# Thinning the TensorE semaphore waits in the pipelined graph-convolution tokeniser

A Trainium2 kernel in raw Bass, reviewed for correctness before it was run.

## The reference

~~~python
import numpy as np
import jax
import jax.numpy as jnp
def _softmax(x, axis=-1):
    return jax.nn.softmax(x, axis=axis)
def _gelu(x):
    return jax.nn.gelu(x, approximate=True)
def _silu(x):
    return jax.nn.silu(x)
def _sigmoid(x):
    return jax.nn.sigmoid(x)
def _layernorm(x, axis=-1, eps=1e-05):
    m = jnp.mean(x, axis=axis, keepdims=True)
    v = jnp.var(x, axis=axis, keepdims=True)
    return (x - m) / jnp.sqrt(v + eps)
def _scatter_add(tgt, idx, src, axis=0):
    return tgt.at[idx].add(src)
def _segment_sum(src, seg, n):
    return jax.ops.segment_sum(src, seg, n)
kernel_name = 'mk_early_fusion_d1_tok_img256_r4_139581'
def setup_inputs(seed: int=0):
    np.random.seed(seed)
    _w = jnp.asarray
    def _rec_inputs():
        import jax
        import jax.numpy as jnp
        _rk = jax.random.key(seed)
        x = -0.000798584 + 1.00089 * jax.random.normal(jax.random.fold_in(_rk, 1), (64, 64, 75, 3), jnp.float32)
        txt = 0.0043597 + 0.112233 * jax.random.normal(jax.random.fold_in(_rk, 2), (64, 32, 64), jnp.float32)
        return (x, txt)
    x, txt = _rec_inputs()
    def _L0_tok_setup():
        import jax, jax.numpy as jnp
        import numpy as np
        EPS = 1e-05
        B, T, V = (32, 64, 75)
        DIMS = [3, 128, 128, 64]
        def _layer(x, A, W, b, g, be, m, v, relu):
            x = jnp.einsum('btvc,co->btvo', x, W)
            x = jnp.einsum('uv,btvo->btuo', A, x)
            x = x + b
            x = (x - m) * (g * jax.lax.rsqrt(v + EPS)) + be
            if relu:
                x = jax.nn.relu(x)
            return x
        key = jax.random.key(seed)
        ks = jax.random.split(key, 32)
        inp = {'x': jax.random.normal(ks[0], (B, T, V, DIMS[0]), dtype=jnp.float32), 'A': jax.random.uniform(ks[1], (V, V), dtype=jnp.float32) / V}
        ki = 2
        for i in range(3):
            cin, cout = (DIMS[i], DIMS[i + 1])
            bound = float(np.sqrt(6.0 / (cin + cout)))
            inp[f'W{i}'] = jax.random.uniform(ks[ki], (cin, cout), minval=-bound, maxval=bound, dtype=jnp.float32)
            ki += 1
            inp[f'b{i}'] = jnp.zeros((cout,), dtype=jnp.float32)
            inp[f'g{i}'] = jnp.ones((cout,), dtype=jnp.float32)
            inp[f'be{i}'] = jnp.zeros((cout,), dtype=jnp.float32)
            inp[f'm{i}'] = 0.1 * jax.random.normal(ks[ki], (cout,), dtype=jnp.float32)
            ki += 1
            inp[f'v{i}'] = jax.random.uniform(ks[ki], (cout,), minval=0.5, maxval=1.5, dtype=jnp.float32)
            ki += 1
        return inp
    _L0_tok_all = _L0_tok_setup()
    _L0_tok_in = {k: v for k, v in _L0_tok_all.items() if k in ('A', 'W0', 'b0', 'g0', 'be0', 'm0', 'v0', 'W1', 'b1', 'g1', 'be1', 'm1', 'v1', 'W2', 'b2', 'g2', 'be2', 'm2', 'v2')}
    del _L0_tok_all
    def _L0_attn_setup():
        import jax, jax.numpy as jnp
        import numpy as np
        key = jax.random.key(seed)
        ks = jax.random.split(key, 4)
        B, S, D = (4, 1024, 64)
        x = jax.random.normal(ks[0], (B, S, D), dtype=jnp.float32)
        Wq = jax.random.normal(ks[1], (D, D), dtype=jnp.float32) * 0.02
        Wk = jax.random.normal(ks[2], (D, D), dtype=jnp.float32) * 0.02
        Wv = jax.random.normal(ks[3], (D, D), dtype=jnp.float32) * 0.02
        bq = jnp.zeros((D,), dtype=jnp.float32)
        bk = jnp.zeros((D,), dtype=jnp.float32)
        bv = jnp.zeros((D,), dtype=jnp.float32)
        return {'x': x, 'Wq': Wq, 'bq': bq, 'Wk': Wk, 'bk': bk, 'Wv': Wv, 'bv': bv}
    _L0_attn_all = _L0_attn_setup()
    _L0_attn_in = {k: v for k, v in _L0_attn_all.items() if k in ('Wq', 'bq', 'Wk', 'bk', 'Wv', 'bv')}
    del _L0_attn_all
    def _L0_ffn_setup():
        import jax, jax.numpy as jnp
        import numpy as np
        C = 64
        EPS = 1e-05
        N_ITERS = 30
        def _layernorm(x, w, bias):
            mu = jnp.mean(x, axis=-1, keepdims=True)
            var = jnp.mean(jnp.square(x - mu), axis=-1, keepdims=True)
            return (x - mu) * jax.lax.rsqrt(var + EPS) * w + bias
        key = jax.random.key(seed)
        kx, kw, kb, klw, klb = jax.random.split(key, 5)
        x = jax.random.normal(kx, (8, 512, C), dtype=jnp.float32)
        bound = 1.0 / np.sqrt(C)
        W = jax.random.uniform(kw, (C, C), minval=-bound, maxval=bound, dtype=jnp.float32)
        b = jax.random.uniform(kb, (C,), minval=-bound, maxval=bound, dtype=jnp.float32)
        ln_w = jnp.ones((C,), dtype=jnp.float32)
        ln_b = jnp.zeros((C,), dtype=jnp.float32)
        return {'x': x, 'ln_w': ln_w, 'ln_b': ln_b, 'W': W, 'b': b}
    _L0_ffn_all = _L0_ffn_setup()
    _L0_ffn_in = {k: v for k, v in _L0_ffn_all.items() if k in ('ln_w', 'ln_b', 'W', 'b')}
    del _L0_ffn_all
    return {'x': x, 'txt': txt, 'L0_tok_A': _L0_tok_in['A'], 'L0_tok_W0': _L0_tok_in['W0'], 'L0_tok_b0': _L0_tok_in['b0'], 'L0_tok_g0': _L0_tok_in['g0'], 'L0_tok_be0': _L0_tok_in['be0'], 'L0_tok_m0': _L0_tok_in['m0'], 'L0_tok_v0': _L0_tok_in['v0'], 'L0_tok_W1': _L0_tok_in['W1'], 'L0_tok_b1': _L0_tok_in['b1'], 'L0_tok_g1': _L0_tok_in['g1'], 'L0_tok_be1': _L0_tok_in['be1'], 'L0_tok_m1': _L0_tok_in['m1'], 'L0_tok_v1': _L0_tok_in['v1'], 'L0_tok_W2': _L0_tok_in['W2'], 'L0_tok_b2': _L0_tok_in['b2'], 'L0_tok_g2': _L0_tok_in['g2'], 'L0_tok_be2': _L0_tok_in['be2'], 'L0_tok_m2': _L0_tok_in['m2'], 'L0_tok_v2': _L0_tok_in['v2'], 'L0_attn_Wq': _L0_attn_in['Wq'], 'L0_attn_bq': _L0_attn_in['bq'], 'L0_attn_Wk': _L0_attn_in['Wk'], 'L0_attn_bk': _L0_attn_in['bk'], 'L0_attn_Wv': _L0_attn_in['Wv'], 'L0_attn_bv': _L0_attn_in['bv'], 'L0_ffn_ln_w': _L0_ffn_in['ln_w'], 'L0_ffn_ln_b': _L0_ffn_in['ln_b'], 'L0_ffn_W': _L0_ffn_in['W'], 'L0_ffn_b': _L0_ffn_in['b']}
def reference(x, txt, L0_tok_A, L0_tok_W0, L0_tok_b0, L0_tok_g0, L0_tok_be0, L0_tok_m0, L0_tok_v0, L0_tok_W1, L0_tok_b1, L0_tok_g1, L0_tok_be1, L0_tok_m1, L0_tok_v1, L0_tok_W2, L0_tok_b2, L0_tok_g2, L0_tok_be2, L0_tok_m2, L0_tok_v2, L0_attn_Wq, L0_attn_bq, L0_attn_Wk, L0_attn_bk, L0_attn_Wv, L0_attn_bv, L0_ffn_ln_w, L0_ffn_ln_b, L0_ffn_W, L0_ffn_b):
    import jax
    import jax.numpy as jnp
    def _L0_tok_ref(x, A, W0, b0, g0, be0, m0, v0, W1, b1, g1, be1, m1, v1, W2, b2, g2, be2, m2, v2):
        import jax, jax.numpy as jnp
        import numpy as np
        EPS = 1e-05
        B, T, V = (32, 64, 75)
        DIMS = [3, 128, 128, 64]
        def _layer(x, A, W, b, g, be, m, v, relu):
            x = jnp.einsum('btvc,co->btvo', x, W)
            x = jnp.einsum('uv,btvo->btuo', A, x)
            x = x + b
            x = (x - m) * (g * jax.lax.rsqrt(v + EPS)) + be
            if relu:
                x = jax.nn.relu(x)
            return x
        x = _layer(x, A, W0, b0, g0, be0, m0, v0, relu=True)
        x = _layer(x, A, W1, b1, g1, be1, m1, v1, relu=True)
        x = _layer(x, A, W2, b2, g2, be2, m2, v2, relu=False)
        return x.mean(axis=2)
    def _L0_attn_ref(x, Wq, bq, Wk, bk, Wv, bv):
        import jax, jax.numpy as jnp
        import numpy as np
        Q = jnp.einsum('bsd,de->bse', x, Wq) + bq
        K = jnp.einsum('bsd,de,->bse'.replace(',->', '->'), x, Wk) + bk
        V = jnp.einsum('bsd,de->bse', x, Wv) + bv
        scale = 1.0 / jnp.sqrt(jnp.asarray(Q.shape[-1], dtype=jnp.float32))
        scores = jnp.einsum('bqd,bkd->bqk', Q, K) * scale
        weights = jax.nn.softmax(scores, axis=-1)
        return jnp.einsum('bqk,bkd->bqd', weights, V)
    def _L0_ffn_ref(x, ln_w, ln_b, W, b):
        import jax, jax.numpy as jnp
        import numpy as np
        C = 64
        EPS = 1e-05
        N_ITERS = 30
        def _layernorm(x, w, bias):
            mu = jnp.mean(x, axis=-1, keepdims=True)
            var = jnp.mean(jnp.square(x - mu), axis=-1, keepdims=True)
            return (x - mu) * jax.lax.rsqrt(var + EPS) * w + bias
        def step(h, _):
            h = h + 0.01 * jnp.tanh(h)
            h = h * jax.nn.sigmoid(h)
            h = _layernorm(h, ln_w, ln_b)
            h = jnp.einsum('bsc,dc->bsd', h, W) + b
            return (h, None)
        x, _ = jax.lax.scan(step, x, None, length=N_ITERS)
        return x
    h = _L0_tok_ref(x, L0_tok_A, L0_tok_W0, L0_tok_b0, L0_tok_g0, L0_tok_be0, L0_tok_m0, L0_tok_v0, L0_tok_W1, L0_tok_b1, L0_tok_g1, L0_tok_be1, L0_tok_m1, L0_tok_v1, L0_tok_W2, L0_tok_b2, L0_tok_g2, L0_tok_be2, L0_tok_m2, L0_tok_v2)
    h = jnp.concatenate([h, txt], axis=1)
    h = h + _L0_attn_ref(_layernorm(h, axis=-1), L0_attn_Wq, L0_attn_bq, L0_attn_Wk, L0_attn_bk, L0_attn_Wv, L0_attn_bv)
    h = h + _L0_ffn_ref(_layernorm(h, axis=-1), L0_ffn_ln_w, L0_ffn_ln_b, L0_ffn_W, L0_ffn_b)
    return h
_drawn_inputs = setup_inputs
def setup_inputs(seed=0):
    import zlib
    import numpy as np
    out = dict(_drawn_inputs(seed))
    spreads = {'L0_tok_b0': (0.0, 0.1),
     'L0_tok_g0': (1.0, 0.2),
     'L0_tok_be0': (0.0, 0.1),
     'L0_tok_b1': (0.0, 0.1),
     'L0_tok_g1': (1.0, 0.2),
     'L0_tok_be1': (0.0, 0.1),
     'L0_tok_b2': (0.0, 0.1),
     'L0_tok_g2': (1.0, 0.2),
     'L0_tok_be2': (0.0, 0.1),
     'L0_attn_bq': (0.0, 0.472),
     'L0_attn_bk': (0.0, 2.0),
     'L0_attn_bv': (0.0, 0.1),
     'L0_ffn_ln_w': (1.0, 0.2),
     'L0_ffn_ln_b': (0.0, 0.1)}
    factors = {'L0_tok_A': 8.0, 'L0_attn_Wq': 5.698}
    for name, (base, spread) in spreads.items():
        noise = np.random.default_rng([zlib.crc32(name.encode()), seed]).standard_normal(out[name].shape)
        drawn = base * np.exp(spread * noise) if base else spread * noise
        out[name] = jnp.asarray(drawn.astype(out[name].dtype))
    for name, factor in factors.items():
        out[name] = (out[name] * factor).astype(out[name].dtype)
    return out
~~~

## The kernel before

This version passed the check below.

Parts that the change does not touch are left out, as marked.

~~~python
from contextlib import ExitStack
import numpy as np
import concourse.bass as bass
from concourse import mybir
F32 = mybir.dt.float32
F16 = mybir.dt.float16
BF16 = mybir.dt.bfloat16
I32 = mybir.dt.int32
ALU = mybir.AluOpType
ACT = mybir.ActivationFunctionType
AX_X = mybir.AxisListType.X
RMAX = bass.bass_isa.ReduceOp.max
P = 128
B, T, V, CIN = 64, 64, 75, 3
FRAMES = B * T
C = 128
D = 64
TXT = 32
S = T + TXT
EPS = 1e-5
QUART = 4
GF = 5
GV = GF * V
PAIRS = QUART // 2
HALF = 64
CHUNKS = 6
GP = CHUNKS * HALF
HC = CHUNKS // 2 * C
GROUPS = 205
QF = GROUPS * GF
QROWS = QF * V
ZF = 41
ZK = GROUPS // ZF
ZN = ZK * QUART
ITERS = 30
FCH = 6
FR = B * S // P // FCH
FW = FR * D
def chunk_frames(t):
    return t * HALF // V, (min((t + 1) * HALF, GV) - 1) // V
SPAN = [(chunk_frames(t)[0], (chunk_frames(t)[1] - chunk_frames(t)[0] + 1) * V) for t in range(CHUNKS)]
BAND0 = [sum(w for f, w in SPAN[:t]) for t in range(CHUNKS)]
BANDW = sum(w for f, w in SPAN)
def band_pieces():
    out = []
    for t in range(CHUNKS):
        r = 0
        while r < HALF and t * HALF + r < GV:
            f, v = divmod(t * HALF + r, V)
            n = min(V - v, HALF - r)
# ... lines 51 to 53 left out
def build(nc, x_v, txt, AT, A, W0T, W1, W2, par01, par1, par2, weights, out):
    zs = nc.dram_tensor("z_rows", [GROUPS, 2, 2, CIN, PAIRS * HC], F16, kind="Internal").ap()
    h2_dram = nc.dram_tensor("h2_rows", [B * S, D], F32, kind="Internal").ap()
    ctx = ExitStack()
    def sb(name, shape, dt=F32):
        return ctx.enter_context(nc.sbuf_tensor(name, shape, dt))
    def sem(name):
        return ctx.enter_context(nc.semaphore(name))
    with ctx:
        ps = ctx.enter_context(nc.psum_tensor("ps", [P, 8, 512], F32))
# ... lines 64 to 94 left out
        z_stored = [(sem(f"z_stored_by_sync{k}"), sem(f"z_stored_by_pool{k}")) for k in range(ZK)]
        zst_loaded = [sem(f"z_static_loaded{i}") for i in range(2)]
        with nc.sbuf_tensor("zp", [P, ZK, 2, 2, PAIRS * HC], F16) as zp:
            setup(nc, ps, x_v, AT, A, W0T, W1, W2, par01, par1, par2, zs, zp, zst, z_stored, zst_loaded,
                  AThi, ATlo, abar, W0K, W1hi, W1lo, W1s, negb1, W2s, b2row, ident, w4, w_clear)
            tokenise(nc, ps, zs, zst, z_stored, zst_loaded, pooledT, AThi, ATlo, abar, W0K, W1hi, W1lo, W1s, negb1, load_last)
        fuse(nc, ps, pooledT, h2_dram, W2s, b2row, ident, w4, wcol, wrow, wfT, h, w_loaded, txt_loaded, out)
ZSTORES = 2
def fetch(eng, zs, zst, zst_loaded, it, par):
    src = zs[bass.ds(it, 1)].rearrange("one h w c e -> h (one w c) e")
    for half in range(2):
        eng.dma_start(zst[HALF * half:HALF * half + 4 * CIN, par],
                      src[half].rearrange("(one r) e -> one r e", one=1).to_broadcast([2, 2 * CIN, PAIRS * HC])
                      ).then_inc(zst_loaded[par], 16)
def setup(nc, ps, x_v, AT, A, W0T, W1, W2, par01, par1, par2, zs, zp, zst, z_stored, zst_loaded,
          AThi, ATlo, abar, W0K, W1hi, W1lo, W1s, negb1, W2s, b2row, ident, w4, w_clear):
    with ExitStack() as ctx:
        def sb(name, shape, dt=F32):
            return ctx.enter_context(nc.sbuf_tensor(name, shape, dt))
        def sem(name):
            return ctx.enter_context(nc.semaphore(name))
        XW = QUART * GF * CIN * ZF
        ZP = CIN * ZF
# ... lines 118 to 144 left out
        BANKS = 7
# ... lines 146 to 174 left out
        NPAR = 7
# ... lines 176 to 186 left out
        with nc.Block() as block:
# ... lines 188 to 197 left out
            def _(sp):
# ... lines 199 to 204 left out
                for k in range(ZK):
                    store_z(sp, z_stored[k][0], k, (0, 1), False)
                    if k < 2:
                        for stored in z_stored[0]:
                            sp.wait_ge(stored, ZSTORES * 16)
                        fetch(sp, zs, zst, zst_loaded, k, k)
            @block.scalar
            def _(act):
# ... lines 213 to 344 left out
                v_.tensor_copy(sz[:], sc[:, 5:6]).then_inc(sz_ready, 1)
                dve.wait_ge(sz_ready, 1)
                v_.reciprocal(sc[:, 12:13], sc[:, 5:6]).then_inc(w_scaled, 1)
                dve.wait_ge(w_scaled, 1)
                def z_low(k):
                    dve.wait_ge(zhi_done, k + 1)
                    v_.scalar_tensor_tensor(low(k), whole(k), sz[0:ZP, :], high(k),
                                            ALU.mult, ALU.subtract).then_inc(zlo_done, 1)
                link(v_.tensor_tensor(sc[:, 12:13], sc[:, 12:13], sc[:, 6:7], ALU.mult))
                link(v_.tensor_tensor(sc[:, 13:14], sc[:, 4:5], sc[:, 6:7], ALU.mult))
                link(v_.tensor_tensor(sc[:, 13:14], sc[:, 13:14], sc[:, 7:8], ALU.mult))
                link(v_.reciprocal(sc[:, 14:15], sc[:, 13:14]))
                link(v_.tensor_scalar(w0[:], w0[:], sc[:, 12:13], None, ALU.mult))
                dve.wait_ge(const_ready, 1)
                v_.tensor_tensor(b2row[:], ps[:, BANKS, D:2 * D], b2r[:], ALU.add)
                z_low(0)
                link(v_.tensor_copy(part[:, 0, :], w0[:]))
                link(v_.tensor_tensor(part[:, 1, :], w0[:], part[:, 0, :], ALU.subtract))
                link(v_.tensor_tensor(bc[:, 0:1], bc[:, 0:1], sc[:, 6:7], ALU.mult))
                for i in range(3):
                    link(v_.tensor_copy(bpart[:, i:i + 1], bc[:, 0:1]))
                    link(v_.tensor_tensor(bc[:, 0:1], bc[:, 0:1], bpart[:, i:i + 1], ALU.subtract))
                for i, src in enumerate((part[:, 0, :], part[:, 0, :], part[:, 1, :], part[:, 1, :], bpart[:])):
                    v_.tensor_copy(stack[:].rearrange("p (h r) -> p h r", h=2)[:, :, 3 * i:3 * i + 3],
                                   src.rearrange("p (one r) -> p one r", one=1).to_broadcast([P, 2, 3])).then_inc(stack_ready, 1)
                z_low(1)
                dve.wait_ge(hi_made, 1)
                v_.scalar_tensor_tensor(ATlo[:], band[:], sc[:, 4:5], AThi[:], ALU.mult, ALU.subtract)
                dve.wait_ge(hi_made, 2)
                v_.scalar_tensor_tensor(W1lo[:], w1[:], sc[:, 7:8], W1hi[:], ALU.mult, ALU.subtract)
                v_.tensor_scalar(W1s[:], w1[:], sc[:, 7:8], None, ALU.mult)
                v_.tensor_scalar(negb1[:], bc[:, 1:2], sc[:, 13:14], -1.0, ALU.mult, ALU.mult)
                z_low(2)
                dve.wait_ge(stack_t, 1)
                v_.tensor_copy(W0K[:], ps[:, BANKS, C:2 * C])
                v_.tensor_scalar(W2s[:], w2[:], sc[:, 14:15], None, ALU.mult)
                for k in range(3, ZK):
                    z_low(k)
            @block.tensor
            def _(pe):
                pe.wait_ge(at_loaded, 16)
                pe.wait_ge(pad_clear, 1)
                def mix_input(n):
                    k, q = divmod(n, QUART)
                    if q == 0:
                        pe.wait_ge(x_loaded[k], 16)
                    if n >= BANKS:
                        pe.wait_ge(zf_done, n - BANKS + 1)
                    for s in range(GF):
                        at_ = (q * GF + s) * ZP
                        last = nc.tensor.matmul(ps[0:ZP, n % BANKS, s * V:(s + 1) * V],
                                                xs[:, k, at_:at_ + ZP], at[:],
                                                start=True, stop=True)
                    last.then_inc(z_ready, 1)
                for n in range(ZN):
                    mix_input(n)
                    if n == 3:
                        pe.wait_ge(pool_filled, 1)
                        pe.wait_ge(abar_ready, 1)
                        nc.tensor.matmul(ps[:, BANKS, 0:1], ones[0:V, :], acol[:, 1:2], start=True, stop=True)
                        pe.wait_ge(loaded, NPAR * 16)
                        nc.tensor.matmul(ps[:, BANKS, 2 * C:2 * C + V], ones[0:V, :], a_rows[:], start=True, stop=True).then_inc(asum_ready, 1)
                    if n == 11:
                        pe.wait_ge(cvec_ready, 1)
                        nc.tensor.matmul(ps[:, BANKS, D:2 * D], cvec[:], w2[:], start=True, stop=True).then_inc(const_ready, 1)
                    if n == 15:
                        pe.wait_ge(stack_ready, 5)
                        pe.wait_ge(id_made, 2)
                        nc.tensor.transpose(ps[:, BANKS, C:2 * C], stack[:], ident[:]).then_inc(stack_t, 1)
def tokenise(nc, ps, zs, zst, z_stored, zst_loaded, pooledT, AThi, ATlo, abar, W0K, W1hi, W1lo, W1s, negb1, load_last):
    with ExitStack() as ctx:
        def sb(name, shape, dt=F32):
            return ctx.enter_context(nc.sbuf_tensor(name, shape, dt))
        def sem(name):
            return ctx.enter_context(nc.semaphore(name))
        y0hi = sb("y0hi", [P, 2, PAIRS, 2 * HC], F16)
        y0lo = sb("y0lo", [P, 2, PAIRS, 2 * HC], F16)
        y0f = sb("y0_whole", [P, PAIRS, HC])
        z1hi = sb("z1hi", [P, 2, 2, GV], F16)
        z1lo = sb("z1lo", [P, 2, 2, GV], F16)
        z1f = sb("z1_whole", [P, 2, QUART - 1, GV])
        y1 = sb("y1", [P, 2, QUART, GF, V])
        y0_ready = sem("y0_ready")
        y0hi_done = sem("y0hi_done")
        y0f_done = sem("y0_whole_done")
        y0lo_by_pool = sem("y0lo_by_pool")
        y0lo_by_dve = sem("y0lo_by_dve")
        z1_ready = sem("z1_ready")
        z1hi_done = sem("z1hi_done")
        z1lo_done = [sem("z1lo_by_dve"), sem("z1lo_by_pool")]
        z1f_done = sem("z1_whole_done")
        y1_ready = [sem("y1_ready_first"), sem("y1_ready_second")]
        y1_done = [sem("y1_done_first"), sem("y1_done_second")]
        halved = sem("halved")
        pooled = [sem("pooled_first"), sem("pooled_second")]
        Y0B, Z1B = 0, 2
        Y1B = ((5, 4), (6, 7))
        LAST = GROUPS - 1
        U1 = V // 2
        def steps(eng, body):
            for it in range(3):
                body(it, it % 2, (it - 1) // 2)
            with eng.Fori(1, LAST // 2 - 1) as k:
                body(k * 2 + 1, 1, k)
                body(k * 2 + 2, 0, k)
            body(LAST - 1, 1, LAST // 2 - 1)
            body(LAST, 0, LAST // 2 - 1, last=True)
        def late(n, k):
            return not isinstance(n, int) or n >= k
        def unit(it, p):
            return it * PAIRS + p
        with nc.Block() as block:
            @block.sync
            def _(sp):
                for pair in z_stored[1:]:
                    for stored_k in pair:
                        sp.wait_ge(stored_k, ZSTORES * 16)
                def body(it, par, pair, last=False):
                    if not isinstance(it, int) or it + 2 <= LAST:
                        sp.wait_ge(y0_ready, it * PAIRS + PAIRS)
                        fetch(sp, zs, zst, zst_loaded, it + 2, par)
                steps(sp, body)
                load_last(sp)
            @block.tensor
            def _(pe):
                def layer0(it, par, p, loads):
                    n = unit(it, p)
                    if late(n, 1):
                        pe.wait_ge(y0f_done, n)
                        pe.wait_ge(y0lo_by_dve, n)
                    pe.wait_ge(zst_loaded[par], loads * (2 * 16))
                    for t in range(CHUNKS // 2):
                        for half in range(2):
                            rows = slice(HALF * half, HALF * half + HALF)
                            c0 = p * HC + t * C
                            last = nc.tensor.matmul(ps[:, Y0B + half, t * C:(t + 1) * C], zst[rows, par, c0:c0 + C],
                                                    W0K[rows, :], start=True, stop=True, skip_group_check=True)
                    last.then_inc(y0_ready, 1)
                def mix(it, par, p):
                    n = unit(it, p)
                    pe.wait_ge(y0lo_by_pool, n + 1)
                    pe.wait_ge(y0lo_by_dve, n + 1)
                    if late(it, 1):
                        if p == 0:
                            pe.wait_ge(z1lo_done[0], it)
                            pe.wait_ge(z1hi_done, it * 2)
                        else:
                            for i in range(2):
                                pe.wait_ge(y1_done[i], unit(it - 1, 0) + 1)
                    for t in range(CHUNKS):
                        f0, w = SPAN[t]
                        for y, a in ((y0hi, AThi), (y0hi, ATlo), (y0lo, AThi)):
                            for j in range(2):
                                rows = slice(HALF * j, HALF * j + HALF)
                                last = nc.tensor.matmul(ps[:, Z1B + 2 * p + j, f0 * V:f0 * V + w],
                                                        y[rows, par, p, t * C:(t + 1) * C], a[rows, BAND0[t]:BAND0[t] + w],
                                                        start=(t == 0 and y is y0hi and a is AThi),
                                                        stop=(t == CHUNKS - 1 and y is y0lo), skip_group_check=True)
                    last.then_inc(z1_ready, 1)
                def layer1(it, par, p):
                    n = unit(it, p)
                    if p == 0:
                        pe.wait_ge(z1f_done, it * 3 + 3)
                        for i in range(2):
                            pe.wait_ge(z1lo_done[i], it + 1)
                            o = ps[:, Y1B[0][i], 0:GV]
                            nc.tensor.matmul(o, W1hi[:], z1hi[:, par, i, :], start=True, stop=False)
                            nc.tensor.matmul(o, W1hi[:], z1lo[:, par, i, :], start=False, stop=False)
                            nc.tensor.matmul(o, W1lo[:], z1hi[:, par, i, :], start=False, stop=True).then_inc(y1_ready[i], 1)
                    else:
                        for i in range(2):
                            pe.wait_ge(z1f_done, it * 3 + 2 + i)
                            if late(it, 1):
                                pe.wait_ge(y1_done[i], n - 1)
                            nc.tensor.matmul(ps[:, Y1B[1][i], 0:GV], W1s[:], z1f[:, par, 1 + i, :],
                                             start=True, stop=True).then_inc(y1_ready[i], 1)
                layer0(0, 0, 0, 1)
                layer0(0, 0, 1, 1)
                def body(it, par, pair, last=False):
                    if not last:
                        layer0(it + 1, 1 - par, 0, pair + 2)
                    mix(it, par, 0)
                    mix(it, par, 1)
                    if not last:
                        layer0(it + 1, 1 - par, 1, pair + 2)
                    if late(it, 1):
                        layer1(it - 1, 1 - par, 1)
                    layer1(it, par, 0)
                steps(pe, body)
                layer1(LAST, 0, 1)
            @block.scalar
            def _(act):
                def y0_high(it, par, p):
                    act.wait_ge(y0_ready, unit(it, p) + 1)
                    if late(it, 1):
                        act.wait_ge(y0lo_by_pool, unit(it, p) - 1)
                    nc.scalar.activation(y0hi[:, par, p, HC:2 * HC], ps[:, Y0B + 1, 0:HC], ACT.Relu).then_inc(y0hi_done, 1)
                    nc.scalar.activation(y0hi[:, par, p, 0:HC], ps[:, Y0B, 0:HC], ACT.Relu).then_inc(y0hi_done, 1)
                    nc.scalar.activation(y0f[:, p, :], ps[:, Y0B, 0:HC], ACT.Relu).then_inc(y0f_done, 1)
                def z1_high(it, par, p):
                    act.wait_ge(z1_ready, unit(it, p) + 1)
                    if p == 0:
                        nc.scalar.activation(z1hi[:, par, 0, :], ps[:, Z1B, 0:GV], ACT.Identity).then_inc(z1hi_done, 1)
                    for i in range(1 - p, 2):
                        nc.scalar.activation(z1f[:, par, 2 * p + i - 1, :], ps[:, Z1B + 2 * p + i, 0:GV],
                                             ACT.Identity).then_inc(z1f_done, 1)
                    if p == 0:
                        nc.scalar.activation(z1hi[:, par, 1, :], ps[:, Z1B + 1, 0:GV], ACT.Identity).then_inc(z1hi_done, 1)
                y0_high(0, 0, 0)
                y0_high(0, 0, 1)
                def body(it, par, pair, last=False):
                    if not last:
                        y0_high(it + 1, 1 - par, 0)
                    z1_high(it, par, 0)
                    z1_high(it, par, 1)
                    if not last:
                        y0_high(it + 1, 1 - par, 1)
                steps(act, body)
            @block.gpsimd
            def _(pool):
                def y0_low(it, par, p):
                    pool.wait_ge(y0f_done, unit(it, p) + 1)
                    nc.gpsimd.tensor_tensor(y0lo[:, par, p, 0:HC], y0f[:, p, :], y0hi[:, par, p, 0:HC],
                                            ALU.subtract).then_inc(y0lo_by_pool, 1)
                def z1_low(it, par):
                    pool.wait_ge(z1hi_done, it * 2 + 2)
                    nc.gpsimd.tensor_tensor(z1lo[:, par, 1, :], z1f[:, par, 0, :], z1hi[:, par, 1, :],
                                            ALU.subtract).then_inc(z1lo_done[1], 1)
                def halve(it, par, p):
                    n = unit(it, p)
                    pool.wait_ge(y1_done[0], n + 1)
                    pool.wait_ge(y1_done[1], n + 1)
                    y = y1[:, par, 2 * p:2 * p + 2].rearrange("p q f v -> p (q f) v")
                    nc.gpsimd.tensor_tensor(y[:, :, U1:2 * U1], y[:, :, U1:2 * U1], y[:, :, 0:U1], ALU.add).then_inc(halved, 1)
                y0_low(0, 0, 0)
                y0_low(0, 0, 1)
                def body(it, par, pair, last=False):
                    if not last:
                        y0_low(it + 1, 1 - par, 0)
                    z1_low(it, par)
                    if late(it, 1):
                        halve(it - 1, 1 - par, 0)
                    if not last:
                        y0_low(it + 1, 1 - par, 1)
                    if late(it, 1):
                        halve(it - 1, 1 - par, 1)
                steps(pool, body)
                for p in range(PAIRS):
                    halve(LAST, 0, p)
            @block.vector
            def _(dve):
                def y0_low(it, par, p):
                    dve.wait_ge(y0hi_done, unit(it, p) * 2 + 1)
                    nc.vector.scalar_tensor_tensor(y0lo[:, par, p, HC:2 * HC], ps[:, Y0B + 1, 0:HC], 0.0,
                                                   y0hi[:, par, p, HC:2 * HC], ALU.max, ALU.subtract).then_inc(y0lo_by_dve, 1)
                def z1_low(it, par):
                    dve.wait_ge(z1hi_done, it * 2 + 1)
                    nc.vector.tensor_tensor(z1lo[:, par, 0, :], ps[:, Z1B, 0:GV], z1hi[:, par, 0, :], ALU.subtract).then_inc(z1lo_done[0], 1)
                def weigh(it, par, p, i):
                    if late(it, 2):
                        dve.wait_ge(pooled[p], it - 1)
                    dve.wait_ge(y1_ready[i], unit(it, p) + 1)
                    nc.vector.scalar_tensor_tensor(y1[:, par, 2 * p + i].rearrange("p f v -> p (f v)"), ps[:, Y1B[p][i], 0:GV],
                                                   negb1[:, 0:1], abar[:].rearrange("p f v -> p (f v)"),
                                                   ALU.max, ALU.mult).then_inc(y1_done[i], 1)
                def pool_nodes(it, par, p):
                    dve.wait_ge(halved, unit(it, p) + 1)
                    nc.vector.tensor_reduce(pooledT[:, 2 * p:2 * p + 2, bass.ds(it * GF, GF)], y1[:, par, 2 * p:2 * p + 2, :, U1:V],
                                            AX_X, ALU.add).then_inc(pooled[p], 1)
                y0_low(0, 0, 0)
                y0_low(0, 0, 1)
                def body(it, par, pair, last=False):
                    if not last:
                        y0_low(it + 1, 1 - par, 0)
                    if late(it, 2):
                        pool_nodes(it - 2, par, 1)
                    z1_low(it, par)
                    if late(it, 2):
                        pool_nodes(it - 2, par, 0)
                    if late(it, 1):
                        weigh(it - 1, 1 - par, 1, 0)
                    if not last:
                        y0_low(it + 1, 1 - par, 1)
                    if late(it, 1):
                        weigh(it - 1, 1 - par, 1, 1)
                    weigh(it, par, 0, 0)
                    weigh(it, par, 0, 1)
                steps(dve, body)
                weigh(LAST, 0, 1, 0)
                weigh(LAST, 0, 1, 1)
                for it in (LAST - 1, LAST):
                    for p in range(PAIRS):
                        pool_nodes(it, it % 2, p)
def fuse(nc, ps, pooledT, h2_dram, W2s, b2row, ident, w4, wcol, wrow, wfT, h, w_loaded, txt_loaded, out):
    with ExitStack() as keep:
        def kept(name, shape, dt=F32):
            return keep.enter_context(nc.sbuf_tensor(name, shape, dt))
        wq, wk, wv, wf = (w4[:, i, :] for i in range(4))
        bqk, bvrow = wcol[:, 0:2], wrow[:, 0, :]
        pct = kept("pct", [P, P])
        ones = kept("ones_b", [P, P], BF16)
        brow = kept("brow", [P, FW], BF16)
        expo = kept("expo", [P, FR])
        h2r = kept("h2r", [P, FCH, FW])
        h2_loaded = keep.enter_context(nc.semaphore("h2_loaded"))
        pairs = kept("bn_pairs_h", [S, B // 2, 6])
        mean = pairs[:].rearrange("p j (i k) -> p (j i) k", i=2)[:, :, 1]
        rstd = kept("rstd", [S, B])
        with nc.Block() as block:
            prepare, last_pass = feed_forward(nc, keep, ps, h2r, h2_loaded, ident, wf, pct, ones, brow, expo, out)
            token = tokens(nc, keep, ps, pooledT, W2s, b2row, ident, w4, wcol, wrow, wfT, w_loaded, txt_loaded,
                           pct, ones, brow, expo, h, pairs, rstd)
            attend = attention(nc, keep, ps, h2_dram, h2r, h2_loaded, ident, wq, wk, wv, bqk, bvrow, h, mean, rstd)
# ... lines 658 to 681 left out
def tokens(nc, ctx, ps, pooledT, W2s, b2row, ident, w4, wcol, wrow, wfT, w_loaded, txt_loaded,
# ... lines 683 to 685 left out
    BG = 8
    NT = B // BG
    AHEAD = 3
    MEANS = (4, 3)
    NW = 6
    frames = pooledT[:].rearrange("p q f -> p (q f)")
    square = pairs[:].rearrange("p j (i k) -> p (j i) k", i=2)[:, :, 2]
    def sb(name, shape, dt=F32):
        return ctx.enter_context(nc.sbuf_tensor(name, shape, dt))
    def sem(name):
        return ctx.enter_context(nc.semaphore(name))
# ... lines 697 to 714 left out
    def bank(g):
        return 7 - g if g < AHEAD else 7
    def batches(g):
        return slice(g * BG, (g + 1) * BG)
    def make_tokens(pe, g):
        if g >= AHEAD:
            pe.wait_ge(tok_done, g if g > AHEAD else 1)
        for j in range(BG):
            b = g * BG + j
# ... lines 724 to 734 left out
    def tensor_step(pe, t):
# ... lines 736 to 738 left out
        if t == 3:
            pe.wait_ge(tok_done, AHEAD)
        if t % 2 == 0 and 2 <= t and t // 2 + 2 < NT:
            make_tokens(pe, t // 2 + 2)
    def scalar(act):
# ... lines 744 to 755 left out
    def gpsimd_step(pool, t):
        if t % 2 == 0 and t // 2 < NT:
            g = t // 2
            pool.wait_ge(var_ready, g + 1)
# ... lines 760 to 799 left out
    def vector_step(dve, t):
        if t % 2 == 1 and (t + 3) // 2 < NT:
            finish(dve, (t + 3) // 2)
    return {"tensor": tensor, "tensor_step": tensor_step, "scalar": scalar, "gpsimd": gpsimd, "gpsimd_step": gpsimd_step,
# ... lines 804 to 806 left out
def attention(nc, ctx, ps, h2_dram, h2r, h2_loaded, ident, wq, wk, wv, bqk, bvrow, h, mean, rstd):
    v_ = nc.vector
    NG = 16
    GB = B // NG
    GP = GB // 2
    SCALE = float(D) ** -0.5
    def sb(name, shape, dt=F32):
        return ctx.enter_context(nc.sbuf_tensor(name, shape, dt))
    def sem(name):
        return ctx.enter_context(nc.semaphore(name))
# ... lines 817 to 849 left out
    HT, QK, VB, SC, PT, AV = 0, 1, 2, 3, 5, 6
    ORDER = [j for i in range(2) for j in range(i, GB, 2)]
# ... lines 852 to 872 left out
    def gpsimd(pool, token, prepare):
        def body(t, on):
            if on(0):
                g = t
                if not isinstance(g, int) or g >= 1:
                    pool.wait_ge(hn_ready, g)
                nc.gpsimd.tensor_tensor(hc[:], h[:, grp(g), :], spread(mean[:, grp(g)], S, GB),
                                        ALU.subtract).then_inc(centred, 1)
                pool.wait_ge(centred, g + 1)
                if not isinstance(g, int) or g >= 1:
                    pool.wait_ge(hT_ready, g)
                nc.gpsimd.tensor_tensor(hn[:], hc[:], spread(rstd[:, grp(g)], S, GB), ALU.mult).then_inc(hn_ready, 1)
# ... lines 885 to 890 left out
    def tensor(pe, token):
        def body(t, on):
            if on(4):
                g = t - 4
                pe.wait_ge(prT_done, g + 1)
                if not isinstance(g, int) or g >= 1:
                    pe.wait_ge(av_done, g)
                for i, j in enumerate(ORDER):
# ... lines 899 to 901 left out
            if on(2):
                g = t - 2
                pe.wait_ge(qk_done, 2 * g + 2)
                if not isinstance(g, int) or g >= 1:
                    pe.wait_ge(dif_done, g)
                for j in ORDER:
# ... lines 908 to 911 left out
            if on(3):
                g = t - 3
                pe.wait_ge(exp_done, g + 1)
                if not isinstance(g, int) or g >= 1:
                    pe.wait_ge(prT_done, g)
                for j in range(GB):
                    last = nc.tensor.transpose(ps[0:S, PT, j * S:(j + 1) * S], pr[:, j, :], ident[0:S, 0:S])
                last.then_inc(prT_ready, 1)
            if on(1):
                g = t - 1
                pe.wait_ge(hT_done, g + 1)
                if not isinstance(g, int) or g >= 1:
                    pe.wait_ge(qk_done, 2 * g)
                    pe.wait_ge(val_done, g)
# ... lines 926 to 932 left out
            if on(0):
                g = t
                pe.wait_ge(hn_ready, g + 1)
                if not isinstance(g, int) or g >= 1:
                    pe.wait_ge(hT_done, g)
                for i in range(GP):
# ... lines 939 to 942 left out
    def scalar(act):
        def body(t, on):
# ... lines 945 to 960 left out
            if on(2):
                g = t - 2
                act.wait_ge(dif_done, g + 1)
                if not isinstance(g, int) or g >= 1:
                    act.wait_ge(den_done, g)
                nc.scalar.activation(pr[:].rearrange("p b s -> p (b s)"), dif[:].rearrange("p b s -> p (b s)"),
                                     ACT.Exp, scale=SCALE).then_inc(exp_done, 1)
        steps(act, body)
    def vector(dve, token, prepare):
        def body(t, on):
# ... lines 971 to 986 left out
            if on(2):
                g = t - 2
                dve.wait_ge(top_done, g + 1)
                if not isinstance(g, int) or g >= 1:
                    dve.wait_ge(exp_done, g)
                v_.tensor_tensor(dif[:].rearrange("p (i j) s -> p i j s", i=2), scores,
# ... lines 993 to 1006 left out
def feed_forward(nc, ctx, ps, h2, h2_loaded, ident, wf, pct, ones, brow, expo, out):
    v_ = nc.vector
    CH, CR, W = FCH, FR, FW
    CP = CR // 2
    TB = CH
    NG = 6
    N = ITERS * CH
    LAG = 5
    def sb(name, shape, dt=F32):
        return ctx.enter_context(nc.sbuf_tensor(name, shape, dt))
    def sem(name):
        return ctx.enter_context(nc.semaphore(name))
# ... lines 1019 to 1045 left out
    def steps(eng, body, before=None):
        for s in range(2 * CH):
            if before and s < CH:
                before(s)
            body(s, s % CH, lambda lag, s=s: s - lag >= 0, lambda lag, s=s: (s - lag) // 2 - CH // 2)
# ... lines 1051 to 1055 left out
    def opening(n):
        return isinstance(n, int) and n < CH
    def late(n, k):
        return not isinstance(n, int) or n >= k
    def squares(pairs, b):
        return pairs[:, b].rearrange("p j (i k) -> p (j i) k", i=2)[:, :, 2]
# ... lines 1062 to 1065 left out
    STATS_AT, ROOT_AT, CENTRE_AT, SCALE_AT = (10, 12, 14, 17), (11, 13, 15, 19), (12, 14, 16, 19), (13, 15, 17)
    EARLY = len(STATS_AT)
    LATE_STATS_AT, LATE_SCALE_AT = (2, 4), (1, 3, 5)
# ... lines 1069 to 1086 left out
    def gpsimd(pool):
# ... lines 1088 to 1090 left out
        def body(s, c, on, half):
            if on(1):
                n, b = s - 1, (c - 1) % 2
                pool.wait_ge(var_done, n + 1)
                if late(n, 2):
                    pool.wait_ge(gn_done, n - 1)
                nc.gpsimd.tensor_tensor(rs[:, b, :], var[:, b, :], expo[:], ALU.pow).then_inc(rs_done, 1)
        steps(pool, body, before)
    def scalar(act):
        nc.scalar.activation(warm[:], ident[:, 0:1], ACT.Silu)
        def body(s, c, on, half):
            if on(0):
                if opening(s):
                    act.wait_ge(x0_ready, s + 1)
                else:
                    act.wait_ge(x_ready, s - CH + 1)
                if late(s, CH + 2):
                    act.wait_ge(y_ready[c % 2], half(2) + 1)
                elif late(s, 2):
                    act.wait_ge(y0_made, s - 1)
                nc.scalar.activation(th[:, c % 2, :], x0[:, c, :] if opening(s) else ps[:, c, :],
                                     ACT.Tanh).then_inc(th_done, 1)
            if on(1):
                n, cn = s - 1, (c - 1) % CH
                if opening(n):
                    act.wait_ge(y0_made, n + 1)
                else:
                    act.wait_ge(y_ready[cn % 2], half(1) + 1)
                if late(n, NG):
                    act.wait_ge(gn_done, n - NG + 1)
                nc.scalar.activation(g_[:, cn % NG].rearrange("p r d -> p (r d)"), x0[:, cn, :] if opening(n) else ps[:, cn, :],
                                     ACT.Silu).then_inc(g_done, 1)
            if on(4):
                n, b = s - 4, c % 2
                act.wait_ge(gT_ready, n + 1)
                if late(n, 2):
                    act.wait_ge(x_ready, n - 1)
                nc.scalar.activation(gT[:, b, :], ps[:, TB + b, :], ACT.Identity).then_inc(gT_done, 1)
        steps(act, body)
    def tensor(pe):
        def body(s, c, on, half):
            if on(5):
# ... lines 1133 to 1138 left out
                last.then_inc(x_ready, 1)
            if on(0) and c % 2 == 0 and not opening(s):
                pe.wait_ge(th_done, s + 1)
                nc.tensor.matmul(ps[:, c, :], pct[:], th[:, c % 2, :], start=False, stop=True,
                                 skip_group_check=True).then_inc(y_ready[0], 1)
            if on(3):
                n, b = s - 3, (c - 3) % 2
                pe.wait_ge(gn_done, n + 1)
                if late(n, 2):
                    pe.wait_ge(gT_done, n - 1)
                for j in range(CP):
# ... lines 1150 to 1172 left out
    def vector(dve):
        def before(s):
# ... lines 1175 to 1179 left out
            if s in LATE_SCALE_AT:
                c = EARLY - 1 + LATE_SCALE_AT.index(s)
                if c < EARLY:
                    dve.wait_ge(centred[0], c + 1)
                else:
                    dve.wait_ge(centred[1], c - EARLY + 1)
                first_scale(dve, c)
        def body(s, c, on, half):
            if on(0) and opening(s):
                dve.wait_ge(th_done, s + 1)
                v_.scalar_tensor_tensor(x0[:, c, :], th[:, c % 2, :], 0.01, x0[:, c, :],
                                        ALU.mult, ALU.add).then_inc(y0_made, 1)
            elif on(0) and c % 2 == 1:
                dve.wait_ge(th_done, s + 1)
                v_.scalar_tensor_tensor(ps[:, c, :], th[:, c % 2, :], 0.01, ps[:, c, :],
                                        ALU.mult, ALU.add).then_inc(y_ready[1], 1)
            if on(3):
                n, cn, b = s - 3, (c - 3) % CH, (c - 3) % 2
                dve.wait_ge(rs_done, n + 1)
                if late(n, 2):
                    dve.wait_ge(gT_ready, n - 1)
                v_.tensor_tensor(gn[:, b].rearrange("p j (i d) -> p (j i) d", i=2), g_[:, cn % NG],
                                 spread(rs[:, b, :], P, CR), ALU.mult).then_inc(gn_done, 1)
            if on(1):
                n, cn, b = s - 1, (c - 1) % CH, (c - 1) % 2
                dve.wait_ge(g_done, n + 1)
                if late(n, 2):
                    dve.wait_ge(rs_done, n - 1)
                statistics(dve, g_[:, cn % NG], bs, var, b, n, bn_done, var_done)
# ... lines 1209 to 1214 left out
TOK = ["b", "g", "be", "m", "v"]
def kernel(**inputs):
# ... lines 1217 to 1239 left out
    ap = {k: nc.dram_tensor(f"in_{k}", v.shape, mybir.dt.from_np(v.dtype), kind="ExternalInput").ap()
          for k, v in arrays.items()}
    out = nc.dram_tensor("out_0", (B, S, D), F32, kind="ExternalOutput").ap()
# ... lines 1243 to 1248 left out
~~~

## The change

The tokeniser runs five engines through a software pipeline of 205 groups, and TensorE issues a wait before nearly every burst of matmuls. The change drops the waits that an earlier wait on the same engine, or another engine's in-order instruction stream, already implies. Explicit waits stay at the first and last groups, where the pipeline neighbours that imply them do not run. Results should be unchanged, with less semaphore work on TensorE.

~~~diff
--- before.py
+++ after.py
@@ -471,27 +471,25 @@
                     n = unit(it, p)
                     if late(n, 1):
                         pe.wait_ge(y0f_done, n)
                         pe.wait_ge(y0lo_by_dve, n)
-                    pe.wait_ge(zst_loaded[par], loads * (2 * 16))
+                    if p == 0 or isinstance(it, int) and it == 0:
+                        pe.wait_ge(zst_loaded[par], loads * (2 * 16))
                     for t in range(CHUNKS // 2):
                         for half in range(2):
                             rows = slice(HALF * half, HALF * half + HALF)
                             c0 = p * HC + t * C
                             last = nc.tensor.matmul(ps[:, Y0B + half, t * C:(t + 1) * C], zst[rows, par, c0:c0 + C],
                                                     W0K[rows, :], start=True, stop=True, skip_group_check=True)
                     last.then_inc(y0_ready, 1)
-                def mix(it, par, p):
+                def mix(it, par, p, last_one):
                     n = unit(it, p)
-                    pe.wait_ge(y0lo_by_pool, n + 1)
-                    pe.wait_ge(y0lo_by_dve, n + 1)
-                    if late(it, 1):
-                        if p == 0:
-                            pe.wait_ge(z1lo_done[0], it)
-                            pe.wait_ge(z1hi_done, it * 2)
-                        else:
-                            for i in range(2):
-                                pe.wait_ge(y1_done[i], unit(it - 1, 0) + 1)
+                    if last_one:
+                        pe.wait_ge(y0lo_by_dve, n + 1)
+                    if p == 1 or not late(it, 1):
+                        pe.wait_ge(y0lo_by_pool, n + 1)
+                    if p == 1 and late(it, 1):
+                        pe.wait_ge(y1_done[1], unit(it - 1, 0) + 1)
                     for t in range(CHUNKS):
                         f0, w = SPAN[t]
                         for y, a in ((y0hi, AThi), (y0hi, ATlo), (y0lo, AThi)):
                             for j in range(2):
@@ -512,20 +510,19 @@
                             nc.tensor.matmul(o, W1hi[:], z1lo[:, par, i, :], start=False, stop=False)
                             nc.tensor.matmul(o, W1lo[:], z1hi[:, par, i, :], start=False, stop=True).then_inc(y1_ready[i], 1)
                     else:
                         for i in range(2):
-                            pe.wait_ge(z1f_done, it * 3 + 2 + i)
-                            if late(it, 1):
-                                pe.wait_ge(y1_done[i], n - 1)
+                            if isinstance(it, int) and it == LAST:
+                                pe.wait_ge(z1f_done, it * 3 + 2 + i)
                             nc.tensor.matmul(ps[:, Y1B[1][i], 0:GV], W1s[:], z1f[:, par, 1 + i, :],
                                              start=True, stop=True).then_inc(y1_ready[i], 1)
                 layer0(0, 0, 0, 1)
                 layer0(0, 0, 1, 1)
                 def body(it, par, pair, last=False):
                     if not last:
                         layer0(it + 1, 1 - par, 0, pair + 2)
-                    mix(it, par, 0)
-                    mix(it, par, 1)
+                    mix(it, par, 0, last)
+                    mix(it, par, 1, last)
                     if not last:
                         layer0(it + 1, 1 - par, 1, pair + 2)
                     if late(it, 1):
                         layer1(it - 1, 1 - par, 1)
~~~

## The check

The check is the build for the chip, then a run in the instruction-level simulator with its race detector on. The run must end, and the outputs must be finite and agree with the reference within bounds. The ways it can end:

A. it passes
B. a data race: two accesses to the same memory (SBUF, PSUM or DRAM) that nothing orders, a PSUM bank conflict among them
C. a semaphore race: a wait that different increments can meet, or an increment or clear that is not ordered with a wait and can change what the wait sees
D. deadlock or hang: instructions wait on each other for ever, whether the build finds the cycle, the simulator stops, or the run times out
E. NaN or inf turns up in an output or on the way
F. wrong values: finite, but they differ from the reference by more than the check allows
G. a read of memory that was never written or still holds another tile's data, or an access out of bounds
H. the build refuses the kernel: no space, an operand or instruction that the hardware rules do not allow, or a check of the builder such as low-precision accumulation
I. the chip stops the program with an error

## The review, before the run

Every removed wait needs a substitute, either an earlier PE wait or the in-order completion of another engine. The old kernel already relied on such reasoning. Its Pool `y0_low` waits only on `y0f_done`, yet reads `y0hi[..., 0:HC]`, which an earlier ACT instruction wrote.

PE order in `body(it)` is layer0(it+1,0), mix(it,0), mix(it,1), layer0(it+1,1), layer1(it-1,1), layer1(it,0).

**zst in `layer0`.** p=1 follows p=0 of the same group with the same `loads` value. The sync engine refills the slot only after `y0_ready` counts both units. Safe.

**`mix(it,0)` inputs.**
- Before the last group, layer0(it+1,0) has waited for `y0f_done` and `y0lo_by_dve` at 2it+2. That covers y0hi and the DVE half of y0lo for both units. The last group keeps an explicit `y0lo_by_dve` wait.
- The Pool half for it ≥ 1 follows from layer1(it-1,0), which waited for `z1lo_done[1]` ≥ it. Pool issues `y0_low(it,0)` before `z1_low(it-1)`. Group 0 keeps its explicit wait. Safe, given in-order Pool completion.

**`mix(it,0)` output, banks 2 and 3.** layer1(it-1,0) waited for `z1f_done` ≥ 3it and both `z1lo_done` ≥ it. This covers ACT's reads of both banks and DVE's read of bank 2. Safe.

**`mix(it,1)`, banks 4 and 5.** DVE runs weigh(it-1,0,0) before weigh(it-1,0,1), so `y1_done[1]` ≥ 2it-1 covers both banks. The Pool wait at 2it+2 is still explicit. Safe.

**`layer1(it,1)` input z1f.** layer1(it,0) has already waited for `z1f_done` ≥ 3it+3. Safe, the last group included.

**`layer1(it,1)` output, banks 6 and 7.** The previous readers are weigh(it-1,1,0) and weigh(it-1,1,1). The removed line was `pe.wait_ge(y1_done[i], n - 1)`.
- For it < LAST, the call sits in `body(it+1)`, after mix(it+1,1) has waited for `y1_done[1]` ≥ 2it+1. DVE runs weigh(it,0,1) after both weigh(it-1,1,*), so the wait is implied.
- For it = LAST = 204, the call is `layer1(LAST, 0, 1)` after `steps`. No mix(205,1) exists to supply that wait.

The last case in numbers: n = 409, so the old wait asked for `y1_done[i]` ≥ 408. The newest such wait on PE is in mix(204,1), for 407, which proves only weigh(203,0,1). Group 203's p=1 matmuls write banks 6 and 7 late in body(204), and weigh(203,1,i) then reads them.

PE next runs layer1(204,0), which waits for `z1f_done` ≥ 615 and both `z1lo_done` ≥ 205. Neither helps:
- DVE's body(204) runs `z1_low(204)` before weigh(203,1,0) and weigh(203,1,1).
- Pool's `z1_low(204)` depends on `z1hi_done`, and the `halve` calls before it reach only group 202.
- ACT never waits on `y1_done`.

The wait kept for LAST, `pe.wait_ge(z1f_done, it * 3 + 2 + i)`, asks for 614 and 615. layer1(204,0) has already established those, and the value says nothing about DVE. PE therefore overwrites banks 6 and 7 with `start=True` while nothing orders DVE's reads of the previous contents before the write. Other work lies between, so simulated time may separate them and the values may come out right. A happens-before detector still has an unordered PE write against a DVE read. The Trainium skill's PSUM page adds that such accesses to one bank and quadrant must be guarded by a semaphore, because the hardware does not arbitrate.

**Other checks.** Write-after-read on z1hi, z1lo, z1f, y0hi and y0lo still runs through `z1_ready` and `y0_ready`, issued after the consuming matmuls. Waits were only removed or kept at met values, so no deadlock is added. Shapes, dtypes and arithmetic are unchanged.

Least trusted: the final `layer1(LAST, 0, 1)` call.

A 6%, B 88%, C 2%, D 1%, E 0.5%, F 1.5%, G 0.5%, H 0.3%, I 0.2%

Forecast: B

## The result

The version failed with a data race.

~~~text
PsumBankConflict: PSUM bank conflict (core 0): PE WRITE(ps) and the earlier DVE READ(ps) both use PSUM bank 6, partitions 0-31, and nothing orders them: the earlier instruction is DVE instruction #1930 and engine PE is only synchronized with DVE instructions through #1928. Two engines may not access one 2048-byte PSUM bank within the same 32-partition quadrant at the same time, reads included and whether or not their bytes overlap (here partitions 0-127 on DVE and 0-127 on PE): the bank is one single-ported RAM per partition and the hardware does not arbitrate. On trn2 the NEFF runs to completion and NRT reports TRAINIUM_NC_ERROR_TYPE_PSUM_COLLISION (NRT_EXEC_COMPLETED_WITH_ERR, code 1004), a colliding read can return corrupted data and a colliding Activation or DVE write is mostly dropped; measured for every pairing of a PE write, an Activation read or write and a DVE read or write in one block, clean across quadrants and across banks. Order the two with a semaphore wait, or put them on different banks. (neuron-cc's scheduler fences such pairs, in a pass concourse does not run; Tile serializes the accesses to each PSUM bank.)
Prior Instruction I-1846 : DVE TensorScalarPtr wait:S[y1_ready_first]>=408 out=[dt.float32@y1_set+2250:[[3000, 128], [1, 375]]] in=[dt.float32@ps_set+3072:[[4096, 128], [1, 375]], dt.float32@negb1_set:[[1, 128], [1, 1]], dt.float32@abar_set:[[375, 128], [1, 375]]] op0=AluOpType.max reverse0=False op1=AluOpType.mult reverse1=False apply_transpose=False is_tensor_scalar_addr=False is_scalar_tensor_tensor=True is_tensor_tensor_scan=False negate_second_output=False  update:S[y1_done_first]++1
Current Instruction I-1355 :  PE Matmult wait:S[z1_whole_done]>=614 out=[dt.float32@ps_set+3072:[[4096, 128], [1, 375]]] in=[dt.float32@z1_whole_set+375:[[2250, 128], [1, 375]], dt.float32@W1s_set:[[128, 128], [1, 128]]] start_tensor_calc=True stop_tensor_calc=True tile_size=(128, 128) tile_position=(0, 0)  update:S[y1_ready_first]++1
~~~

## The repair

A later version passed the same check. Against the failing version:

~~~diff
--- before.py
+++ after.py
@@ -507,18 +507,19 @@
                             pe.wait_ge(z1lo_done[i], it + 1)
                             o = ps[:, Y1B[0][i], 0:GV]
                             nc.tensor.matmul(o, W1hi[:], z1hi[:, par, i, :], start=True, stop=False)
                             nc.tensor.matmul(o, W1hi[:], z1lo[:, par, i, :], start=False, stop=False)
                             nc.tensor.matmul(o, W1lo[:], z1hi[:, par, i, :], start=False, stop=True).then_inc(y1_ready[i], 1)
                     else:
                         for i in range(2):
                             if isinstance(it, int) and it == LAST:
                                 pe.wait_ge(z1f_done, it * 3 + 2 + i)
+                                pe.wait_ge(y1_done[i], n - 1)
                             nc.tensor.matmul(ps[:, Y1B[1][i], 0:GV], W1s[:], z1f[:, par, 1 + i, :],
                                              start=True, stop=True).then_inc(y1_ready[i], 1)
                 layer0(0, 0, 0, 1)
                 layer0(0, 0, 1, 1)
                 def body(it, par, pair, last=False):
                     if not last:
                         layer0(it + 1, 1 - par, 0, pair + 2)
                     mix(it, par, 0, last)
                     mix(it, par, 1, last)
~~~

## Why

The fault is in the last call on TensorE, `layer1(LAST, 0, 1)`, which runs after `steps(pe, body)`. It writes banks 6 and 7 (`Y1B = ((5, 4), (6, 7))`). The previous readers of those banks are `weigh(203, 1, 1, 0)` and `weigh(203, 1, 1, 1)` on DVE. The change removed `pe.wait_ge(y1_done[i], n - 1)` from this path; with n = 409 that wait asked for 408.

For earlier groups an older wait replaces it. The call `layer1(it - 1, 1 - par, 1)` sits in a body after `mix(it, par, 1, last)`, which waits for `y1_done[1]` to reach `unit(it - 1, 0) + 1`. DVE issues that weigh of group it-1 after both p=1 weighs of group it-2, so the value implies that the banks have been read.

The final call has no mix for group 205 in front of it. The last such wait is in mix(204, 1) and asks for 407, which covers `weigh(203, 1, 0, 1)`.

PE then waits for `z1lo_done[0]` at 205 in layer1(204, 0), which covers `z1_low(204)`. In body(204) DVE runs `z1_low`, then `pool_nodes(202, 0, 0)`, then `weigh(203, 1, 1, 0)`. The weigh is thus two instructions past the last synchronised one. That matches the message's #1930 against "through #1928", if separate waits are not counted as instructions.

The two printed instructions agree with this.
- **DVE.** It waits for `y1_ready_first` at 408, which is unit(203, 1) + 1. It writes y1 at 2250 = 1500 + 2·375, that is par 1, slot 2, and reads ps at 3072 = 6·512, bank 6.
- **PE.** It waits for `z1_whole_done` at 614 = 204·3 + 2, which is i = 0 of the final call. It writes bank 6 and reads z1f at 375, that is par 0, slot 1.

The condition `it == LAST` kept the `z1f_done` wait and dropped the `y1_done` wait. The kept wait adds nothing: layer1(204, 0) has already waited for 615, and that semaphore is incremented by ACT, not DVE.

The repair adds one line, `pe.wait_ge(y1_done[i], n - 1)`, under the same `LAST` condition. For i = 0 it waits until `weigh(203, 1, 1, 0)` has completed before PE writes bank 6. For i = 1 it does the same for `weigh(203, 1, 1, 1)` and bank 7.

This is a real ordering of reader before writer, so it cures the race and does not merely silence the check. Nothing else differs in the repair, and that version passed, so the other removals of this change satisfied the check as they stand.

Three things stay open. The output of the failing version is not shown, so whether its numbers were right is unknown. The report names bank 6 only; that bank 7 had the same gap follows from the code. Waiting for `y1_done[1]` at 408 once, ahead of both matmuls of this call, might also order both banks, because DVE runs the i = 1 weigh second; this was not run.

## On a chip

The order is missing in the code itself, so a chip would not enforce it either. If the two accesses overlapped, the Trainium skill's PSUM page (PSUM — Partial Sum Buffer) says the hardware neither arbitrates nor stalls: the run ends with status 1004 and the colliding read mostly gets wrong data. Whether the work between them would keep them apart in time on a chip is not shown.

## The review in hindsight

The review was right, and it named both the call and the reason. The deciding step was to treat the call after `steps` apart from the calls inside the body: "The last case in numbers: n = 409, so the old wait asked for `y1_done[i]` ≥ 408. The newest such wait on PE is in mix(204,1), for 407".

It then tested each remaining wait that might have carried the ordering. The useful one was `z1lo_done`. In DVE's body `z1_low(it, par)` stands before `weigh(it - 1, 1 - par, 1, 0)`, so that wait stops short of the read. The tool's gap from #1928 to #1930 fits this order.

It also saw that the wait kept for `LAST` says nothing about DVE and repeats a value already met, so it could not stand in for the one that was dropped. Its findings that the other removals were safe are borne out by the repaired version, which keeps them and passed. No real flaw shows.

## What to carry to other kernels

When a wait is removed because a neighbouring stage's wait, earlier on the same engine, implies it, list every call site of the code that lost the wait, and check the prologue and epilogue calls outside the loop body separately: the neighbour may not run there. For each site, name the wait that substitutes, work out its value, and place it in the other engine's instruction order to see whether it reaches the last access that must be finished (DMA completion is not FIFO per issuing engine, so for DMAs this reading alone is not enough). A wait kept for the edge case helps only if the increment that meets it is ordered after the access that must be finished; an increment from the right engine can still come too early, as `z1lo_done[0]` does here.
